# A change to a kernel

A Trainium2 kernel in raw Bass. Each change is traced through the code before it is run; then its result is given, and at the end why.

## The inputs

From the reference program:

~~~python
kernel_name = 'mk_metaformer_d2_conv_nhwc96_4aa879'
~~~

The reference program's inputs, by name, type and shape:

~~~text
x: float32 [16, 64, 64, 96]
L0_conv_W1: float32 [384, 96]
L0_conv_b1: float32 [384]
L0_conv_W2: float32 [96, 384]
L0_conv_b2: float32 [96]
L0_conv_coef: float32 [384, 3]
L0_ffn_W1: float32 [384, 96]
L0_ffn_b1: float32 [384]
L0_ffn_W2: float32 [96, 384]
L0_ffn_b2: float32 [96]
L1_conv_W_in: float32 [384, 96]
L1_conv_conv_w: float32 [192, 3]
L1_conv_conv_b: float32 [192]
L1_conv_W_x: float32 [38, 192]
L1_conv_W_dt: float32 [192, 6]
L1_conv_b_dt: float32 [192]
L1_conv_A_log: float32 [192, 16]
L1_conv_D: float32 [192]
L1_conv_W_out: float32 [96, 192]
L1_ffn_W1: float32 [384, 96]
L1_ffn_b1: float32 [384]
L1_ffn_W2: float32 [96, 384]
L1_ffn_b2: float32 [96]
~~~

## The kernel

This version passes the check below. Parts that the changes do not touch are left out, as marked.

~~~python
from contextlib import ExitStack
import concourse.bass as bass
from concourse import mybir
F32 = mybir.dt.float32
F16 = mybir.dt.float16
BF16 = mybir.dt.bfloat16
E5M2 = mybir.dt.float8e5
ACT = mybir.ActivationFunctionType
ALU = mybir.AluOpType
AX_X = mybir.AxisListType.X
SIDE = 64
C = 96
HID = 384
HB = HID // 128
TOKENS = SIDE * SIDE
BANK = 512
GRID = 100
class Chain:
    def __init__(self, eng, sem):
        self.eng, self.sem, self.base, self.n = eng, sem, 0, 0
    def mark(self, ins):
        ins.then_inc(self.sem, 1)
        self.n += 1
    def wait(self):
        self.eng.wait_ge(self.sem, self.base + self.n)
    def done(self, ins):
        self.mark(ins)
        self.wait()
    def enter(self, i, per):
        self.start = self.base + self.n
        self.per = per
        self.base, self.n = self.start + i * per, 0
    def leave(self, count):
        assert self.n == self.per, (self.n, self.per)
        self.base, self.n = self.start + count * self.per, 0
    def restart(self):
        self.wait()
        self.eng.sem_clear(self.sem)
        self.base = self.n = 0
def conv_layer(nc, x, x_out, w, consts):
    images = x.shape[0]
    PAIRS = images // 2
    STEP_C = 4
    UP_STEPS = C // STEP_C
    GC = 5
    GROUPS = GRID // GC
    GN = GC * GRID
    DN_C = 8
    DN_STEPS = C // DN_C
    PIECES = 4
    ROWS = SIDE // PIECES
    LAST_Q = GROUPS // 2 - 1
    START = GROUPS // 2 - 2 * PIECES
    HALF_H = SIDE // 2
    OUT_STEPS = HALF_H * C // BANK
    EPS = 1e-6
    UP_USES = UP_STEPS // 2
    FINE_USES = GROUPS // 2
    PER_IMAGE = [FINE_USES + OUT_STEPS // 2, FINE_USES, GROUPS, GROUPS, GROUPS,
                 FINE_USES + DN_STEPS // 2, FINE_USES + DN_STEPS // 2, OUT_STEPS // 2]
    FIRST = [UP_USES, UP_USES, 0, 0, 0, 0, 0, 0]
    USES = [first + 2 * per for first, per in zip(FIRST, PER_IMAGE)]
    with ExitStack() as ctx:
        def sb(name, shape, dt=F32):
            return ctx.enter_context(nc.sbuf_tensor("conv_" + name, shape, dt))
        def sem(name):
            return ctx.enter_context(nc.semaphore("conv_" + name))
        ps = ctx.enter_context(nc.psum_tensor("conv_ps", [128, 8, BANK], F32))
        image = sb("image", [128, HALF_H, C])
        raw = sb("raw", [128, SIDE, C])
        normed = sb("normed", [128, C, SIDE])
        squares = sb("squares", [128, ROWS, C])
        wide = sb("wide", [128, GRID, C])
# ... lines 74 to 89 left out
        var_sums = sb("var_sums", [128, SIDE])
        stds = sb("stds", [128, SIDE])
        rstds = sb("rstds", [128, SIDE])
        weights_loaded = sem("weights_loaded")
        const_summed = sem("const_summed")
# ... lines 95 to 98 left out
        raw_loaded = sem("raw_loaded")
        centred = sem("centred")
        squared = sem("squared")
        varied = sem("varied")
        rooted = sem("rooted")
        normed_ready = sem("normed_ready")
        staged_ready = sem("staged_ready")
        slope_ready = sem("slope_ready")
# ... lines 107 to 110 left out
        N_LOADS = 8
        def settle(eng):
            eng.sem_inc(settled, 1)
        def nth(p, k, local):
            return p * USES[k] + local
        def up_use(s):
            return s % 2, s // 2
        def image_use(k, i, local):
            return FIRST[k] + i * PER_IMAGE[k] + local
        def dn_use(i, s):
            k = 5 + s % 2
            return k, image_use(k, i, FINE_USES + s // 2)
        def out_use(i, s):
            return (0, image_use(0, i, FINE_USES + s // 2)) if s % 2 == 0 else (7, image_use(7, i, s // 2))
        def hidden_use(i, q, odd):
            return i * GROUPS + q * 2 + odd
        block = ctx.enter_context(nc.Block())
        @block.sync
        def _(sp):
# ... lines 130 to 132 left out
            sp.dma_start(w1_t[0:C, :], w["w1_t"]).then_inc(weights_loaded, 16)
            sp.dma_start(w1_t[C:C + 1, :], w["b1"].unsqueeze(0)).then_inc(weights_loaded, 16)
            sp.dma_start(w2_t[:], w["w2_t"].rearrange("(j p) c -> p j c", p=128)).then_inc(weights_loaded, 16)
            sp.dma_start(coef[:], w["coef"].rearrange("(j p) k -> p j k", p=128)).then_inc(weights_loaded, 16)
            sp.dma_start(b2_row[:], w["b2"].unsqueeze(0)).then_inc(weights_loaded, 16)
            def load_raw(first):
                for i in range(2):
                    sp.dma_start(raw[64 * i:64 * i + 64, :, :], x[first(i)].rearrange("b h w c -> (b w) h c")
                                 ).then_inc(raw_loaded, 16)
            load_raw(lambda i: slice(i, i + 1))
            sp.wait_ge(const_ready, 1)
            sp.dma_start(narrow[GRID:GRID + 1, :, :], const_row[:].unsqueeze(1).to_broadcast([1, SIDE, C])
                         ).then_inc(const_placed, 16)
            sp.sem_inc(image_stored, 32)
            def halves(t, b):
                return [t[b].rearrange("b (s h) w c -> s (b w) h c", s=2)[s] for s in range(2)]
# ... lines 149 to 171 left out
        def _(dve):
            v = nc.vector
            own = Chain(dve, dve_own)
            for k in (0, 2, 3, 4, 5, 7):
                dve.sem_inc(emptied[k], 1)
            own.mark(v.memset(eps[:], EPS))
            own.done(v.memset(fine[C:C + 1, :, :], 1.0))
            dve.wait_ge(weights_loaded, 16 * N_LOADS)
            dve.wait_ge(const_summed, 1)
            v.tensor_tensor(const_row[:], ps[0:1, 7, 0:C], b2_row[:], ALU.add).then_inc(const_ready, 1)
            def rows_of(t):
                return slice(t * ROWS, (t + 1) * ROWS)
            def centre(p, t):
                rows = rows_of(t)
                if t == 0:
                    dve.wait_ge(raw_loaded, (p + 1) * 32)
                own.done(v.tensor_reduce(sums[:, rows], raw[:, rows, :], AX_X, ALU.add))
                own.done(v.tensor_scalar(means[:, rows], sums[:, rows], 1.0 / C, None, ALU.mult))
                v.tensor_tensor(raw[:, rows, :], raw[:, rows, :],
                                means[:, rows].unsqueeze(2).to_broadcast([128, ROWS, C]),
                                ALU.subtract).then_inc(centred, 1)
            def variance(p, t):
                rows = rows_of(t)
                dve.wait_ge(squared, p * PIECES + t + 1)
                v.tensor_reduce(var_sums[:, rows], squares[:], AX_X, ALU.add).then_inc(varied, 1)
            def scale(p, t):
                rows = rows_of(t)
                dve.wait_ge(rooted, p * PIECES + t + 1)
                own.done(v.reciprocal(rstds[:, rows], stds[:, rows]))
                v.tensor_tensor(normed[:, :, rows].rearrange("w c h -> w h c"), raw[:, rows, :],
                                rstds[:, rows].unsqueeze(2).to_broadcast([128, ROWS, C]),
                                ALU.mult).then_inc(normed_ready, 1)
            def to_fine(p, i, q):
                dve.wait_ge(filled[0], nth(p, 0, image_use(0, i, q)) + 1)
                v.tensor_copy(fine[0:C, 0, :], ps[0:C, 0, 0:GN]).then_inc(emptied[0], 1)
            def polys_of(p, i, q, odd, first=False):
                at = hidden_use(i, q, odd)
                if not first:
                    dve.wait_ge(filled[5 + odd], nth(p, 5 + odd, image_use(5 + odd, i, q)))
                for j in range(HB):
                    dve.wait_ge(slope_ready, (p * 2 * GROUPS + at) * HB + j + 1)
                    v.tensor_tensor(poly[:, odd, j, :], ps[:, 2 + j, 0:GN], slope[:, j, :],
                                    ALU.mult).then_inc(emptied[2 + j], 1)
            def to_mixed(p, i, q):
                dve.wait_ge(filled[5], nth(p, 5, image_use(5, i, q)) + 1)
                v.tensor_copy(mixed[:, :, bass.ds(q * (2 * GC), GC)],
                              ps[0:GRID, 5, 0:GC * C].rearrange("h (w c) -> h c w", w=GC)).then_inc(emptied[5], 1)
            def step(p, i, q):
                to_fine(p, i, q)
                polys_of(p, i, q - 1, 1)
                to_mixed(p, i, q - 1)
                polys_of(p, i, q, 0)
            def body(p, last):
# ... lines 225 to 230 left out
                for i in range(2):
                    to_fine(p, i, 0)
                    polys_of(p, i, 0, 0, True)
                    with_norm = i == 1 and not last
                    with dve.Fori(1, START if with_norm else GROUPS // 2) as q:
                        step(p, i, q)
                    if with_norm:
# ... lines 238 to 263 left out
            with dve.Fori(0, PAIRS - 1) as p:
                own.enter(p, 3 * PIECES)
                body(p, False)
            own.leave(PAIRS - 1)
            body(PAIRS - 1, True)
        @block.scalar
        def _(act):
# ... lines 271 to 274 left out
            def square_of(p, t):
                rows = slice(t * ROWS, (t + 1) * ROWS)
                act.wait_ge(centred, p * PIECES + t + 1)
                s_.activation(squares[:], raw[:, rows, :], ACT.Square).then_inc(squared, 1)
            def root_of(p, t):
                rows = slice(t * ROWS, (t + 1) * ROWS)
                act.wait_ge(varied, p * PIECES + t + 1)
                s_.activation(stds[:, rows], var_sums[:, rows], ACT.Sqrt, bias=eps[:, 0:1],
                              scale=1.0 / C).then_inc(rooted, 1)
            def slopes_of(p, i, q, odd):
                for j in range(HB):
                    act.wait_ge(filled[2 + j], nth(p, 2 + j, hidden_use(i, q, odd)) + 1)
                    s_.activation(slope[:, j, :], ps[:, 2 + j, 0:GN], ACT.Identity, bias=coef[:, j, 1:2],
                                  scale=coef[:, j, 2:3]).then_inc(slope_ready, 1)
            def to_fine(p, i, q):
                act.wait_ge(filled[1], nth(p, 1, image_use(1, i, q)) + 1)
                s_.copy(fine[0:C, 1, :], ps[0:C, 1, 0:GN]).then_inc(emptied[1], 1)
            def to_mixed(p, i, q):
                act.wait_ge(filled[6], nth(p, 6, image_use(6, i, q)) + 1)
                s_.copy(mixed[:, :, bass.ds(q * (2 * GC) + GC, GC)],
                        ps[0:GRID, 6, 0:GC * C].rearrange("h (w c) -> h c w", w=GC)).then_inc(emptied[6], 1)
            def step(p, i, q):
                slopes_of(p, i, q - 1, 1)
                to_fine(p, i, q)
                slopes_of(p, i, q, 0)
                to_mixed(p, i, q - 1)
            def body(p, last):
# ... lines 302 to 307 left out
                for i in range(2):
                    to_fine(p, i, 0)
                    slopes_of(p, i, 0, 0)
                    with_norm = i == 1 and not last
                    with act.Fori(1, START if with_norm else GROUPS // 2) as q:
                        step(p, i, q)
                    if with_norm:
# ... lines 315 to 333 left out
        def _(pool):
            with pool.Fori(0, PAIRS) as p:
                for i in range(2):
                    on = slice(64 * i, 64 * i + 64)
                    with pool.Fori(0, GROUPS // 2) as q:
                        pool.wait_ge(emptied[0], nth(p, 0, UP_USES) + 1)
                        pool.wait_ge(emptied[1], nth(p, 1, UP_USES) + 1)
                        for odd in range(2):
                            pool.wait_ge(filled[odd], nth(p, odd, image_use(odd, i, q)))
                            nc.gpsimd.tensor_copy(staged[on, odd, :, :],
                                                  wide[on, bass.ds(q * (2 * GC) + odd * GC, GC), :]
                                                  ).then_inc(staged_ready, 1)
        @block.tensor
        def _(pe):
# ... lines 348 to 352 left out
            def to_grid(p, i, q, odd):
                on = slice(64 * i, 64 * i + 64)
                pe.wait_ge(staged_ready, (p * 2 + i) * GROUPS + q * 2 + odd + 1)
                pe.wait_ge(emptied[odd], nth(p, odd, image_use(odd, i, q)) + 1)
                for g in range(GC):
                    ins = t.matmul(ps[0:C, odd, g * GRID:(g + 1) * GRID], staged[on, odd, g, :], up_t[on, :],
                                   start=True, stop=True)
                ins.then_inc(filled[odd], 1)
            def hidden(p, i, q, odd):
                pe.wait_ge(emptied[odd], nth(p, odd, image_use(odd, i, q)) + 2)
                for j in range(HB):
                    pe.wait_ge(emptied[2 + j], nth(p, 2 + j, hidden_use(i, q, odd)) + 1)
                    t.matmul(ps[:, 2 + j, 0:GN], w1_t[:, j * 128:(j + 1) * 128], fine[:, odd, :],
                             start=True, stop=True).then_inc(filled[2 + j], 1)
            def mix(p, i, q, odd):
                pe.wait_ge(emptied[4], nth(p, 4, hidden_use(i, q, odd)) + 2)
                pe.wait_ge(emptied[5 + odd], nth(p, 5 + odd, image_use(5 + odd, i, q)) + 1)
                for g in range(GC):
                    for j in range(HB):
                        ins = t.matmul(ps[0:GRID, 5 + odd, g * C:(g + 1) * C], poly[:, odd, j, g * GRID:(g + 1) * GRID],
                                       w2_t[:, j, :], start=j == 0, stop=j == HB - 1)
                ins.then_inc(filled[5 + odd], 1)
            pe.wait_ge(const_ready, 1)
            pe.wait_ge(const_placed, 16)
            with pe.Fori(0, PAIRS) as p:
                pe.wait_ge(normed_ready, (p + 1) * PIECES)
                for s in range(UP_STEPS):
                    k, use = up_use(s)
                    pe.wait_ge(emptied[k], nth(p, k, use) + 1)
                    settle(pe)
                    for g in range(STEP_C):
                        for i in range(2):
                            on = slice(64 * i, 64 * i + 64)
                            ins = t.matmul(ps[on, k, g * GRID:(g + 1) * GRID], normed[on, s * STEP_C + g, :], up_t[on, :],
                                           start=True, stop=True)
                    ins.then_inc(filled[k], 1)
# ... lines 389 to 423 left out
def quantized_mlp(nc, name, x, x_out, w, ident_dram):
    PER = 4
    GROUP = 128 * PER
    tokens = x.shape[0] * TOKENS
    GROUPS = tokens // GROUP
    EPS = 1e-5
    U = 8
    SEED = 2
    T_BANK, H_BANK, O_BANK, STAT_BANK = 0, 2, 5, 7
    x_g = x.rearrange("b h w c -> (b h w) c").rearrange("(g p i) c -> g p i c", p=128, i=PER)
    out_g = x_out.rearrange("b h w c -> (b h w) c").rearrange("(g p i) c -> g p i c", p=128, i=PER)
    with ExitStack() as ctx:
        def sb(label, shape, dt=F32):
            return ctx.enter_context(nc.sbuf_tensor(f"{name}_{label}", shape, dt))
        def sem(label):
            return ctx.enter_context(nc.semaphore(f"{name}_{label}"))
        ps = ctx.enter_context(nc.psum_tensor(f"{name}_ps", [128, 8, BANK], F32))
        tok = sb("tok", [128, U, PER, C])
        normed = sb("normed", [128, 2, PER, C])
        stats = sb("stats", [128, PER, 6])
        moments = ps[:, STAT_BANK, 0:4 * PER].rearrange("p (s i k) -> p s i k", s=2, i=PER)
        rstds = ps[:, STAT_BANK, 4 * PER:5 * PER]
        stds = sb("stds", [128, 2, PER])
        x_q = sb("x_q", [C, 2, GROUP], E5M2)
        h_16 = sb("h_16", [128, 2, HB, GROUP], F16)
# ... lines 449 to 466 left out
        loaded = [sem(f"tokens{s}_loaded") for s in range(U)]
        stored = [sem("even_stored"), sem("odd_stored")]
        moments_ready = sem("moments_ready")
        stds_ready = sem("stds_ready")
        normed_ready = sem("normed_ready")
        transposed = sem("transposed")
        xq_ready = sem("xq_ready")
        hidden_ready = sem("hidden_ready")
        h16_ready = sem("h16_ready")
        hq_ready = sem("hq_ready")
        out_ready = sem("out_ready")
        o16_ready = sem("o16_ready")
        y16_ready = sem("y16_ready")
        result_ready = sem("result_ready")
        dve_own = sem("dve_own")
        block = ctx.enter_context(nc.Block())
        def over_steps(eng, step):
            for g in range(U):
                step(0, g, g)
            with eng.Fori(1, GROUPS // U - 1) as q:
                for k in range(U):
                    step(q, k, None)
            for g in range(GROUPS - U, GROUPS + 3):
                step(0, g, g)
        def has(g, lag):
            return g is None or 0 <= g - lag < GROUPS
        @block.sync
        def _(sp):
            for to, of in ((w1_f[:], w["w1_t"]), (w2_f[:], w["w2_t"].rearrange("(j p) c -> p j c", p=128)),
                           (b1_f[:], w["b1"].rearrange("(j p) -> p j", p=128)),
                           (b2_f[:], w["b2"].partition_broadcast(128)), (ident[:], ident_dram)):
                sp.dma_start(to, of, allow_slow_non_contiguous=True).then_inc(weights_loaded, 16)
            def load(q, k):
                g, s = q * U + k, k % U
                sp.dma_start(tok[:, s, :, :], x_g[bass.ds(g, 1)].rearrange("g p i c -> (g p) i c")).then_inc(loaded[s], 16)
            def store(q, k):
                g, s = q * U + k, k % U
                sp.wait_ge(result_ready, g + 1 + SEED)
                sp.dma_start(out_g[bass.ds(g, 1)].rearrange("g p i c -> (g p) i c"), tok[:, s, :, :]).then_inc(stored[s % 2], 16)
            def before():
                for k in range(U):
                    load(0, k)
            def body(q, k):
                store(q, k)
                sp.wait_ge(stored[(k - 1) % 2], (q * (U // 2) + (k + 1) // 2) * 16)
                load(q, k + U - 1)
            before()
            store(0, 0)
            last = GROUPS - U
            turns = last // U
            with sp.Fori(0, turns) as q:
                for k in range(1, U + 1):
                    body(q, k)
            for k in range(1, 1 + last % U):
                body(turns, k)
            for g in range(last + 1, GROUPS):
                store(0, g)
            for s in range(2):
                sp.wait_ge(stored[s], GROUPS // 2 * 16)
        @block.vector
        def _(dve):
            v = nc.vector
            own = Chain(dve, dve_own)
            own.mark(v.memset(eps[:], EPS))
            dve.sem_inc(hq_ready, SEED)
            dve.wait_ge(weights_loaded, 5 * 16)
            v.tensor_copy(w1_q[:], w1_f[:], saturate=False).then_inc(weights_ready, 1)
            v.tensor_copy(w2_q[:], w2_f[:], saturate=False).then_inc(weights_ready, 1)
            own.mark(v.tensor_copy(b1_8[:], b1_f[:], saturate=False))
            own.done(v.tensor_copy(b2_8[:], b2_f[:], saturate=False))
            own.mark(v.tensor_copy(b1_q[:], b1_8[:]))
            v.tensor_copy(b2_q[:], b2_8[:]).then_inc(weights_ready, 1)
            own.wait()
            def statistics(q, k):
                g, s = q * U + k, k % U
                dve.wait_ge(loaded[s], (q + k // U + 1) * 16)
                for i in range(PER):
                    own.mark(v.bn_stats(stats[:, i, :], tok[:, s, i, :]))
                own.wait()
                for i in range(PER):
                    ins = v.bn_aggr(moments[:, s % 2, i, :], stats[:, i, :])
                    own.mark(ins) if i < PER - 1 else ins.then_inc(moments_ready, 1)
                dve.wait_ge(moments_ready, g + 1)
            def normalize(q, k):
                g, s = q * U + k, k % U
                dve.wait_ge(stds_ready, g + 1)
                own.done(v.reciprocal(rstds[:], stds[:, s % 2, :]))
                for i in range(PER):
                    ins = v.scalar_tensor_tensor(normed[:, s % 2, i, :], tok[:, s, i, :], moments[:, s % 2, i, 0:1],
                                                 rstds[:, i:i + 1].to_broadcast([128, C]), ALU.subtract, ALU.mult)
                    own.mark(ins) if i < PER - 1 else ins.then_inc(normed_ready, 1)
            def relu(q, k):
                g, s = q * U + k, k % U
                dve.wait_ge(h16_ready, (g + 1) * HB)
                dve.wait_ge(hq_ready, g + SEED)
                for j in range(HB):
                    own.mark(v.tensor_scalar(r_16[:, j, :], h_16[:, s % 2, j, :], b1_q[:, j:j + 1], 0.0, ALU.add, ALU.max))
                own.wait()
                dve.wait_ge(o16_ready, g + 1)
                v.tensor_copy(h_q[:, s % 2, :, :], r_16[:], saturate=False).then_inc(hq_ready, 1)
            for g in range(2):
                statistics(0, g)
                normalize(0, g)
                own.restart()
            def step(q, k, g):
                own.restart()
                if has(g, -2):
                    statistics(q, k + 2)
                if has(g, 1):
                    relu(q, k - 1)
                if has(g, -2):
                    normalize(q, k + 2)
            over_steps(dve, step)
        @block.scalar
        def _(act):
            s_ = nc.scalar
            def root(q, k):
                g, s = q * U + k, k % U
                act.wait_ge(moments_ready, g + 1)
                s_.activation(stds[:, s % 2, :], moments[:, s % 2, :, 1], ACT.Sqrt, bias=eps[:, 0:1]).then_inc(stds_ready, 1)
            def to_h16(q, k, j):
                g = q * U + k
                if j == 0:
                    act.wait_ge(hq_ready, g + 1)
                act.wait_ge(hidden_ready, g * HB + j + 1)
                s_.copy(h_16[:, k % 2, j, :], ps[:, H_BANK + j, :]).then_inc(h16_ready, 1)
            def quantize(q, k):
                s = k % U
                s_.activation(x_q[:, s % 2, :], ps[0:C, T_BANK + s % 2, :], ACT.Copy, saturate=False).then_inc(xq_ready, 1)
            def to_o16(q, k):
                g, s = q * U + k, k % U
                act.wait_ge(y16_ready, g + 1)
                act.wait_ge(out_ready, g + 1)
                s_.copy(o_16[:, s % 2, :, :], ps[:, O_BANK + s % 2, 0:PER * C].rearrange("p (i c) -> p i c", i=PER)
                        ).then_inc(o16_ready, 1)
            act.sem_inc(o16_ready, SEED)
            root(0, 0)
            root(0, 1)
            act.wait_ge(transposed, 1)
            quantize(0, 0)
            def step(q, k, g):
                if has(g, -2):
                    root(q, k + 2)
                if has(g, 0):
                    to_h16(q, k, 0)
                    if has(g, -1):
                        quantize(q, k + 1)
                    to_h16(q, k, 1)
                    to_h16(q, k, 2)
                if has(g, 2):
                    to_o16(q, k - 2)
            over_steps(act, step)
        @block.gpsimd
        def _(pool):
            def add(q, k):
                g, s = q * U + k, k % U
                pool.wait_ge(o16_ready, g + 1 + SEED)
                pool.wait_ge(result_ready, g + 1)
                nc.gpsimd.tensor_tensor(y_16[:, s % 2, :, :], o_16[:, s % 2, :, :],
                                        b2_q[:].unsqueeze(1).to_broadcast([128, PER, C]), ALU.add).then_inc(y16_ready, 1)
                pool.wait_ge(y16_ready, g + 1 + SEED)
                nc.gpsimd.tensor_tensor(tok[:, s, :, :], tok[:, s, :, :], y_16[:, s % 2, :, :],
                                        ALU.add).then_inc(result_ready, 1)
            pool.sem_inc(result_ready, SEED)
            pool.sem_inc(y16_ready, SEED)
            pool.wait_ge(weights_ready, 3)
            with pool.Fori(0, GROUPS // U) as q:
                for k in range(U):
                    add(q, k)
        @block.tensor
        def _(pe):
            t = nc.tensor
            def transpose(q, k):
                s = k % U
                for i in range(PER):
                    ins = t.transpose(ps[0:C, T_BANK + s % 2, i * 128:(i + 1) * 128], normed[:, s % 2, i, :], ident[:])
                ins.then_inc(transposed, 1)
            def first(q, k):
                s = k % U
                for j in range(HB):
                    t.matmul(ps[:, H_BANK + j, :], w1_q[:, j * 128:(j + 1) * 128], x_q[:, s % 2, :],
                             start=True, stop=True).then_inc(hidden_ready, 1)
            def second(q, k):
                s = k % U
                for i in range(PER):
                    for j in range(HB):
                        ins = t.matmul(ps[:, O_BANK + s % 2, i * C:(i + 1) * C], h_q[:, s % 2, j, i * 128:(i + 1) * 128],
                                       w2_q[:, j, :], start=j == 0, stop=j == HB - 1)
                ins.then_inc(out_ready, 1)
            pe.wait_ge(weights_loaded, 5 * 16)
            pe.wait_ge(weights_ready, 3)
            pe.wait_ge(normed_ready, 1)
            transpose(0, 0)
            def step(q, k, g):
# ... lines 661 to 667 left out
                if has(g, -1):
                    pe.wait_ge(normed_ready, at + 2)
                    transpose(q, k + 1)
                if has(g, 0):
# ... lines 672 to 677 left out
def mamba_layer(nc, x, x_out, w, ident_dram, bc_rows):
    images = x.shape[0]
    PAIRS = images // 2
    T = BANK
    CHUNKS = TOKENS // T
    PER = T // 128
    D = 192
    JB = D // 64
    N = 16
    R = 6
    TAPS = 3
    HALO = TAPS - 1
    EPS = 1e-6
    COUNT = PAIRS * CHUNKS
    SLOTS = 4
    IN_ORDER = (0, 3, 1, 4, 2, 5)
    STATES = 8
    C_SLOTS = 4
    DVE_J = 2
    SPREADS = 4 * 16
    SEED = 2
# ... lines 699 to 701 left out
    with ExitStack() as ctx:
        def sb(label, shape, dt=F32):
            return ctx.enter_context(nc.sbuf_tensor(f"mamba_{label}", shape, dt))
        def sem(label):
            return ctx.enter_context(nc.semaphore(f"mamba_{label}"))
        ps = ctx.enter_context(nc.psum_tensor("mamba_ps", [128, 8, BANK], F32))
        B_BANK, DECAY_BANK, BANK_7 = 3, 4, 7
        tok = sb("tok", [128, SLOTS, 2, PER, C])
        normed = sb("normed", [128, 2, PER, C])
        stats = sb("stats", [128, 2 * PER, 6])
        moments = sb("moments", [128, 2 * PER, 2])
        var_eps = sb("var_eps", [128, 2 * PER])
        log_var = sb("log_var", [128, 2 * PER])
        guess = sb("guess", [128, 2 * PER])
        newton = sb("newton", [128, 2 * PER])
        rstds = sb("rstds", [128, 2 * PER])
        shift = sb("shift", [128, 2 * PER])
        u_t = sb("u_t", [C, 2, HALO + T])
# ... lines 720 to 763 left out
        rstds_ready = sem("rstds_ready")
        normed_ready = sem("normed_ready")
        transposed = sem("transposed")
        tail_saved = sem("tail_saved")
# ... lines 768 to 816 left out
        LOADED = 16 * len(loads)
        block = ctx.enter_context(nc.Block())
        def fresh(n):
            return (n % CHUNKS + CHUNKS - 1) // CHUNKS
        def over_chunks(eng, body, tail=1):
            body(0, True, False)
            with eng.Fori(1, COUNT - tail) as n:
                body(n, False, False)
            for n in range(COUNT - tail, COUNT):
                body(n, False, n == COUNT - 1)
        def slot(tile, k, count):
            return tile[:, bass.ds(k % count, 1)]
        def wait_past(eng, sem, value):
            if not isinstance(value, int) or value > 0:
                eng.wait_ge(sem, value)
        def settle(eng):
            eng.sem_inc(settled, 1)
        def spread_of(m, b, what):
            return spread[:, bass.ds(m % 2, 1), b, what, :, :].rearrange("p s j t -> p (s j) t")
        @block.sync
        def _(sp):
# ... lines 838 to 840 left out
            def address(n, b):
                return bass.ds(n + n // CHUNKS * CHUNKS + b * CHUNKS, 1)
            def load(n):
                for b in range(2):
                    sp.dma_start(slot(tok, n, SLOTS)[:, :, b, :, :], x_c[address(n, b)]
                                 .rearrange("g p i c -> p g i c")).then_inc(tokens_loaded, 16)
            def store(n):
                sp.wait_ge(result_ready, n * 2 + 2 + SEED)
                for b in range(2):
                    sp.dma_start(out_c[address(n, b)].rearrange("g p i c -> p g i c"),
                                 slot(tok, n, SLOTS)[:, :, b, :, :]).then_inc(stored, 16)
            def store_bc(m):
                sp.wait_ge(dbc_ready, m + 1)
                sp.dma_start(bc_rows[bass.ds(m % 2, 1)].rearrange("s r t -> (s r) t"), dbc[0:4 * N, :]
                             ).then_inc(bc_stored, 16)
            def row_of(m, i, first, q):
                at = first + i % 2 * N + i // 2 * 2 + q
                return bc_rows[bass.ds(m % 2, 1)].rearrange("s r t -> (s r) t")[at:at + 1, :].to_broadcast([64, T])
            def load_b(m, i):
                for q in range(2):
                    sp.dma_start(b_all[64 * q:64 * q + 64, i % C_SLOTS, :], row_of(m, i, 0, q)
                                 ).then_inc(b_loaded[i % C_SLOTS], 16)
            def load_c(m, i):
                for q in range(2):
                    sp.dma_start(c_all[64 * q:64 * q + 64, i % C_SLOTS, :], row_of(m, i, 2 * N, q)
                                 ).then_inc(c_loaded[i % C_SLOTS], 16)
            def spread_out(m, j):
                sp.wait_ge(delta_ready, m * JB + j + 1)
                sp.wait_ge(dx_ready, m * JB + j + 1)
                for b in range(2):
                    for q in range(2):
                        sp.dma_start(spread[64 * q:64 * q + 64, bass.ds(m % 2, 1), b, :, j, :]
                                     .rearrange("p s a t -> p (s a) t"),
                                     raw[64 * b:64 * b + 64, :, j, :]).then_inc(spread_loaded[j], 16)
# ... lines 875 to 917 left out
        def _(dve):
# ... lines 919 to 927 left out
            for j in range(JB):
                v.tensor_scalar(d_diag[:, j, :], ident[:], d_skip[:, j:j + 1], None, ALU.mult).then_inc(weights_ready, 1)
            for k in range(TAPS):
                v.tensor_tensor(w_taps[:, k, :], w_in[:, 0:D], conv_w[:, k, :], ALU.mult).then_inc(weights_ready, 1)
            dve.wait_ge(a_ready, 1)
            for q in range(2):
                on = slice(64 * q, 64 * q + 64)
                v.tensor_scalar(a_neg[on, :, :], a_exp[on, :, :].rearrange("p j (h q) -> p q j h", q=2)[:, q],
                                -1.0, None, ALU.mult).then_inc(weights_ready, 1)
            dve.wait_ge(weights_ready, 2 + JB + TAPS)
            def tokens_of(m):
                return slot(tok, m, SLOTS).rearrange("p s b i c -> p (s b i) c")
            def statistics(m):
                dve.wait_ge(tokens_loaded, (m + 1) * 32)
                for i in range(2 * PER):
                    ins = v.bn_stats(stats[:, i, :], tokens_of(m)[:, i, :])
                ins.then_inc(stats_ready, 1)
                dve.wait_ge(stats_ready, m + 1)
                settle(dve)
                for i in range(2 * PER):
                    ins = v.bn_aggr(moments[:, i, :], stats[:, i, :])
                ins.then_inc(moments_ready, 1)
            def inflow_of(n, i):
                u = n * N + i
                if i == 0:
                    for j in range(DVE_J):
                        dve.wait_ge(spread_loaded[j], (n + 1) * SPREADS)
                wait_past(dve, state_ready, (u - 1) * JB)
                dve.wait_ge(b_copied, u + 1)
                v.tensor_tensor(inflow[:, i % 2, 0:DVE_J, :], spread_of(n, i % 2, 1)[:, 0:DVE_J, :],
                                ps[:, B_BANK, :].unsqueeze(1).to_broadcast([128, DVE_J, T]),
                                ALU.mult).then_inc(inflow_ready, 1)
            def scan(n, i, prepare):
                u = n * N + i
                wait_past(dve, part_summed, (u - STATES) // 2 + 1 if isinstance(u, int)
                          else n * (N // 2) + (i - STATES) // 2 + 1)
                dve.wait_ge(decay_ready, u + 1)
                dve.wait_ge(inflow_ready, u + 1)
                for j in range(JB):
# ... lines 967 to 971 left out
                    v.tensor_tensor_scan(state[:, i % STATES, j, :], ps[:, DECAY_BANK + j, :], inflow[:, i % 2, j, :],
                                         start, ALU.mult, ALU.add).then_inc(state_ready, 1)
            def to_dx(m, j):
                dve.wait_ge(delta_ready, m * JB + j + 1)
                v.tensor_tensor(raw[:, 1, j, :], ps[:, BANK_7, :], xc[:, j, :], ALU.mult).then_inc(dx_ready, 1)
            def to_gated(n):
                dve.wait_ge(gate_ready, n + 1)
                dve.wait_ge(part_summed, (n + 1) * (N // 2))
                v.tensor_tensor(gated[:], ps[:, 0:JB, :], slot(gate, n, 2).rearrange("p s j t -> p (s j) t"),
                                ALU.mult).then_inc(gated_ready, 1)
            def to_result(n, half):
                dve.wait_ge(projected, n * 2 + half + 1)
                out = slot(tok, n, SLOTS)[:, :, :, 2 * half:2 * half + 2, :].rearrange("p s b i c -> p (s b) i c")
                v.tensor_tensor(out, out, ps[:, BANK_7, 0:4 * C].rearrange("p (i b c) -> p b i c", i=2, b=2),
                                ALU.add).then_inc(result_ready, 1)
# ... lines 987 to 1011 left out
        def _(act):
# ... lines 1013 to 1016 left out
            def guess_root(m):
                act.wait_ge(var_ready, m + 1)
                s_.activation(log_var[:], var_eps[:], ACT.Ln).then_inc(log_var_ready, 1)
                act.wait_ge(log_var_ready, m + 1)
                s_.activation(guess[:], log_var[:], ACT.Exp, scale=-0.5).then_inc(guess_ready, 1)
            def normalize(m):
                act.wait_ge(rstds_ready, m + 1)
                wait_past(act, transposed, m * 2)
                settle(act)
                tokens = slot(tok, m, SLOTS).rearrange("p s b i c -> p (s b i) c")
                for i in range(2 * PER):
                    ins = s_.activation(normed[:].rearrange("p b i c -> p (b i) c")[:, i, :], tokens[:, i, :],
                                        ACT.Identity, bias=shift[:, i:i + 1], scale=rstds[:, i:i + 1])
                ins.then_inc(normed_ready, 1)
            def to_u(m, b):
                act.wait_ge(transposed, m * 2 + b + 1)
                if b == 0:
                    s_.copy(u_tail[:, 1, :, :], u_t[:, :, T:T + HALO]).then_inc(tail_saved, 1)
                    act.wait_ge(tail_saved, m + 1)
                    s_.copy(u_t[:, :, 0:HALO], u_tail[:, bass.ds(fresh(m), 1), :, :].rearrange("c s b h -> c (s b) h"))
                s_.copy(u_t[:, b, HALO:HALO + T].rearrange("c (p i) -> c i p", i=PER),
                        ps[0:C, BANK_7, :].rearrange("c (i p) -> c i p", i=PER)).then_inc(u_ready[b], 1)
            def to_raw(m, at):
                act.wait_ge(raw_summed, m * 2 * JB + at + 1)
                k = IN_ORDER[at]
                bias = conv_b[:, k:k + 1] if k < JB else 0.0
                s_.activation(raw[:, k // JB, k % JB, :], ps[:, BANK_7, :], ACT.Identity, bias=bias).then_inc(raw_read, 1)
            def silus(m):
                act.wait_ge(raw_read, (m + 1) * 2 * JB)
                wait_past(act, skipped, m)
                s_.activation(xc[:], raw[:, 0, :, :], ACT.Silu).then_inc(xc_ready, 1)
                s_.activation(slot(gate, m, 2).rearrange("p s j t -> p (s j) t"), raw[:, 1, :, :], ACT.Silu
                              ).then_inc(gate_ready, 1)
                nc.scalar.preload_act_table_set("natural_log_exp_and_others")
            def to_dbc(m):
                act.wait_ge(dbc_summed, m + 1)
                s_.copy(dbc[:], ps[0:4 * N + 2 * R, BANK_7, :]).then_inc(dbc_ready, 1)
            def to_v(m, j):
                if j == 0:
                    act.wait_ge(gate_ready, m + 1)
                act.wait_ge(v_summed, m * JB + j + 1)
                s_.activation(pos[:, j, :], ps[:, BANK_7, :], ACT.Relu, bias=b_dt[:, j:j + 1])
                s_.activation(logs[:, j, :], ps[:, BANK_7, :], ACT.Abs, bias=b_dt[:, j:j + 1]).then_inc(v_read, 1)
            def to_e(m, js, count):
                act.wait_ge(v_read, m * JB + js.stop)
                s_.activation(e[:, js, :], logs[:, js, :], ACT.Exp, scale=-1.0).then_inc(e_ready, 1)
            def to_log(m, js, count):
                act.wait_ge(e_ready, m * 2 + count)
                s_.activation(logs[:, js, :], e[:, js, :], ACT.Ln, bias=1.0)
                s_.activation(back[:, js, :], e[:, js, :], ACT.Identity, bias=1.0).then_inc(one_ready, 1)
            def to_back(m, js, count):
                act.wait_ge(one_ready, m * 2 + count)
                s_.activation(back[:, js, :], back[:, js, :], ACT.Identity, bias=1.0, scale=-1.0).then_inc(terms_ready, 1)
            def to_delta(m, j):
                act.wait_ge(delta_summed, m * JB + j + 1)
                s_.copy(pos[:, j, :], ps[:, BANK_7, :]).then_inc(delta_ready, 1)
            def copy_b(n, i):
                u = n * N + i
                act.wait_ge(b_loaded[i % C_SLOTS], (n * (N // C_SLOTS) + i // C_SLOTS + 1) * 32)
                wait_past(act, inflow_ready, u)
                s_.copy(ps[:, B_BANK, :], b_all[:, i % C_SLOTS, :]).then_inc(b_copied, 1)
            def decay_of(n, i):
                u = n * N + i
                for j in range(JB):
                    if i == 0:
                        act.wait_ge(spread_loaded[j], (n + 1) * SPREADS)
                        settle(act)
                    if j != 1:
                        wait_past(act, state_ready, (u - 1) * JB + max(2, j + 1))
                        settle(act)
                    ins = s_.activation(ps[:, DECAY_BANK + j, :], spread_of(n, i % 2, 0)[:, j, :],
                                        ACT.Exp, scale=a_neg[:, j, i // 2:i // 2 + 1])
                ins.then_inc(decay_ready, 1)
# ... lines 1090 to 1171 left out
        def _(pool):
# ... lines 1173 to 1175 left out
            def variances(m):
                pool.wait_ge(moments_ready, m + 1)
                settle(pool)
                g_.tensor_scalar(var_eps[:], moments[:, :, 1], 1.0, EPS, ALU.mult, ALU.add).then_inc(var_ready, 1)
            def refine(m):
                pool.wait_ge(guess_ready, m + 1)
                steps = m * 5 + 1
                g_.tensor_tensor(newton[:], guess[:], guess[:], ALU.mult).then_inc(newton_ready, 1)
                pool.wait_ge(newton_ready, steps + 1)
                g_.tensor_tensor(newton[:], newton[:], var_eps[:], ALU.mult).then_inc(newton_ready, 1)
                pool.wait_ge(newton_ready, steps + 2)
                settle(pool)
                g_.tensor_scalar(newton[:], newton[:], 0.5, -1.5, ALU.mult, ALU.add).then_inc(newton_ready, 1)
                pool.wait_ge(newton_ready, steps + 3)
                g_.tensor_tensor(newton[:], newton[:], guess[:], ALU.mult).then_inc(newton_ready, 1)
                pool.wait_ge(newton_ready, steps + 4)
                settle(pool)
                g_.tensor_scalar(rstds[:], newton[:], -1.0, 0.0, ALU.mult, ALU.add).then_inc(newton_ready, 1)
                g_.tensor_tensor(shift[:], moments[:, :, 0], newton[:], ALU.mult).then_inc(rstds_ready, 1)
            def inflow_of(n, i):
                u = n * N + i
                if i < 2:
                    pool.wait_ge(spread_loaded[DVE_J], (n + 1) * SPREADS)
                pool.wait_ge(b_loaded[i % C_SLOTS], (n * (N // C_SLOTS) + i // C_SLOTS + 1) * 32)
                settle(pool)
                g_.tensor_tensor(inflow[:, i % 2, DVE_J:JB, :].rearrange("p j t -> p (j t)"),
                                 spread_of(n, i % 2, 1)[:, DVE_J, :], b_all[:, i % C_SLOTS, :],
                                 ALU.mult).then_inc(inflow_2_ready, 1)
            variances(0)
            refine(0)
# ... lines 1206 to 1209 left out
            def body(n, first, last):
                more = not (isinstance(n, int) and n + 2 >= COUNT)
                for i in range(N):
                    u = n * N + i
                    pool.wait_ge(state_ready, (u + 1) * JB)
                    g_.tensor_tensor(carry[:, 1, i, :], state[:, i % STATES, :, T - 1], ones[:],
                                     ALU.mult).then_inc(carry_saved, 1)
                    pool.wait_ge(carry_saved, u + 1)
                    settle(pool)
                    pool.wait_ge(c_loaded[i % C_SLOTS], (n * (N // C_SLOTS) + i // C_SLOTS + 1) * 32)
                    g_.tensor_tensor(state[:, i % STATES, :, :], state[:, i % STATES, :, :],
                                     c_all[:, i % C_SLOTS, :].unsqueeze(1).to_broadcast([128, JB, T]),
                                     ALU.mult).then_inc(part_ready, 1)
                    if i < N - 2:
                        inflow_of(n, i + 2)
# ... lines 1225 to 1232 left out
        def _(pe):
            t = nc.tensor
            pe.wait_ge(weights_ready, 2 + JB + TAPS)
            def transpose(m, b):
                if b == 0:
                    pe.wait_ge(normed_ready, m + 1)
                    if not (isinstance(m, int) and m <= 2):
                        pe.wait_ge(result_ready, m * 2 - 2)
                    wait_past(pe, delta_ready, m * JB)
                    wait_past(pe, dx_ready, m * JB)
                else:
                    pe.wait_ge(u_ready[0], m + 1)
                for i in range(PER):
                    ins = t.transpose(ps[0:C, BANK_7, i * 128:(i + 1) * 128], normed[:, b, i, :], ident[:])
                ins.then_inc(transposed, 1)
            def project_in(m, at):
                k = IN_ORDER[at]
                if at == 0:
                    pe.wait_ge(u_ready[0], m + 1)
                    pe.wait_ge(u_ready[1], m + 1)
                else:
                    pe.wait_ge(raw_read, m * 2 * JB + at)
                j = k % JB
                for b in range(2):
                    rows = slice(64 * b, 64 * b + 64)
                    if k < JB:
                        for tap in range(TAPS):
                            ins = t.matmul(ps[rows, BANK_7, :], w_taps[:, tap, j * 64:(j + 1) * 64],
                                           u_t[:, b, tap:tap + T], start=tap == 0, stop=tap == TAPS - 1)
                    else:
                        ins = t.matmul(ps[rows, BANK_7, :], w_in[:, D + j * 64:D + (j + 1) * 64],
                                       u_t[:, b, HALO:HALO + T], start=True, stop=True)
                ins.then_inc(raw_summed, 1)
            def project_dbc(m):
                pe.wait_ge(xc_ready, m + 1)
                pe.wait_ge(raw_read, (m + 1) * 2 * JB)
                for j in range(JB):
                    ins = t.matmul(ps[0:4 * N + 2 * R, BANK_7, :], w_x[:, j, :], xc[:, j, :],
                                   start=j == 0, stop=j == JB - 1)
                ins.then_inc(dbc_summed, 1)
            def project_v(m, j):
                if j == 0:
                    pe.wait_ge(dbc_ready, m + 1)
                else:
                    pe.wait_ge(v_read, m * JB + j)
                t.matmul(ps[:, BANK_7, :], w_dt[4 * N:4 * N + 2 * R, j, :], dbc[4 * N:4 * N + 2 * R, :],
                         start=True, stop=True).then_inc(v_summed, 1)
            def sum_delta(m, j):
                pe.wait_ge(terms_ready, m * 2 + min(j, 1) + 1)
                if j == 0:
                    pe.wait_ge(v_read, (m + 1) * JB)
                else:
                    pe.wait_ge(delta_ready, m * JB + j)
                    pe.wait_ge(dx_ready, m * JB + j)
                for at, term in enumerate((pos, logs, e, back)):
                    ins = t.matmul(ps[:, BANK_7, :], ident[:], term[:, j, :], start=at == 0, stop=at == 3)
                ins.then_inc(delta_summed, 1)
            def skip(n):
                wait_past(pe, gated_ready, n)
                for j in range(JB):
                    ins = t.matmul(ps[:, j, :], d_diag[:, j, :], xc[:, j, :], start=True, stop=False)
                ins.then_inc(skipped, 1)
            def accumulate(n, pair):
                pe.wait_ge(part_ready, n * N + pair * 2 + 2)
                for j in range(JB):
                    for b in range(2):
                        ins = t.matmul(ps[64 * b:64 * b + 64, j, :], fold[:], state[:, (pair * 2 + b) % STATES, j, :],
                                       start=False, stop=pair == N // 2 - 1)
                ins.then_inc(part_summed, 1)
            def project_out(n, half):
                pe.wait_ge(gated_ready, n + 1)
                for i in range(2):
                    for j in range(JB):
                        ins = t.matmul(ps[:, BANK_7, i * 2 * C:(i + 1) * 2 * C],
                                       gated[:, j, :].rearrange("d (p i) -> d i p", i=PER)[:, 2 * half + i, :],
                                       w_out[:, j, :], start=j == 0, stop=j == JB - 1)
                ins.then_inc(projected, 1)
# ... lines 1310 to 1321 left out
            def body(n, first, last):
                more = not (isinstance(n, int) and n + 2 >= COUNT)
                for i in range(N):
# ... lines 1325 to 1348 left out
                    if i == 8 and not first:
                        if last:
                            pe.wait_ge(result_ready, n * 2)
                        else:
                            pe.wait_ge(v_read, (n + 2) * JB)
                        project_out(n - 1, 0)
# ... lines 1355 to 1360 left out
                    if i == 12 and not first:
                        if last:
                            pe.wait_ge(result_ready, n * 2 + 1)
                        else:
                            pe.wait_ge(delta_ready, (n + 2) * JB)
                            pe.wait_ge(dx_ready, (n + 2) * JB)
# ... lines 1367 to 1380 left out
def kernel(**inputs):
# ... lines 1382 to 1386 left out
    def given(name, a):
        a = np.ascontiguousarray(a)
        arrays["in_" + name] = a
        return nc.dram_tensor("in_" + name, a.shape, mybir.dt.from_np(a.dtype), kind="ExternalInput").ap()
# ... lines 1391 to 1402 left out
    def mlp(layer):
        a = {k: np.asarray(inputs[f"L{layer}_ffn_{k}"]) for k in ("W1", "b1", "W2", "b2")}
        return {"w1_t": given(f"mlp{layer}_w1_t", a["W1"].T), "b1": given(f"mlp{layer}_b1", a["b1"]),
                "w2_t": given(f"mlp{layer}_w2_t", a["W2"].T), "b2": given(f"mlp{layer}_b2", a["b2"])}
# ... lines 1407 to 1410 left out
    for key, name in names.items():
        a = np.asarray(inputs["L1_conv_" + name])
        mamba[key] = given("mamba_" + key, a.T if key.endswith("_t") and key != "b_dt" else a)
    ident = given("ident", np.eye(128, dtype=np.float32))
    mid = [nc.dram_tensor(f"x{i}", tuple(x.shape), F32, kind="Internal").ap() for i in (1, 2, 3)]
    bc_rows = nc.dram_tensor("bc_rows", (2, 64, BANK), F32, kind="Internal").ap()
    out = nc.dram_tensor("out", tuple(x.shape), F32, kind="ExternalOutput").ap()
# ... lines 1418 to 1423 left out
~~~

## The check

Each version is built for the chip and then run in the instruction-level simulator with its race detector on. The run must end, and the outputs must be finite and agree with the reference within bounds. A version can fail by a data race, a semaphore race, a deadlock, NaN or inf, wrong values, a read of memory that it has not written, or a refusal by the build. The simulator fills memory that was never written with NaN and refuses most reads of bytes that still belong to an earlier tile. The race detector takes semaphore waits and drains, with what follows from them, as order. Queue order serves between TensorE's matmuls and transposes, except in the row-tile case below; on another engine it does not order a compute instruction's write after an earlier compute instruction's read, whatever the distance. It also counts as data races, when nothing orders them, two engines on one PSUM bank and 32-partition quadrant, reads included; two matmuls from different row tiles of one tiling mode into one bank and quadrant; and two Pool instructions in which different Q7 cores both read or both write the same 16 partitions, the cores being counted from each operand's start partition. A wait on an engine's compute instruction covers its earlier compute instructions. Most reads of SBUF or PSUM bytes last written under another tensor's name are refused, padding included.

## Change 1, to the kernel above

~~~diff
--- before.py
+++ after.py
@@ -550,11 +550,11 @@
             def normalize(q, k):
                 g, s = q * U + k, k % U
                 dve.wait_ge(stds_ready, g + 1)
-                own.done(v.reciprocal(rstds[:], stds[:, s % 2, :]))
-                for i in range(PER):
-                    ins = v.scalar_tensor_tensor(normed[:, s % 2, i, :], tok[:, s, i, :], moments[:, s % 2, i, 0:1],
-                                                 rstds[:, i:i + 1].to_broadcast([128, C]), ALU.subtract, ALU.mult)
-                    own.mark(ins) if i < PER - 1 else ins.then_inc(normed_ready, 1)
+                own.mark(v.reciprocal(rstds[:], stds[:, s % 2, :]))
+                own.done(v.tensor_tensor(normed[:, s % 2, :, :], tok[:, s, :, :],
+                                         moments[:, s % 2, :, 0].unsqueeze(2).to_broadcast([128, PER, C]), ALU.subtract))
+                v.tensor_tensor(normed[:, s % 2, :, :], normed[:, s % 2, :, :],
+                                rstds.unsqueeze(2).to_broadcast([128, PER, C]), ALU.mult).then_inc(normed_ready, 1)
             def relu(q, k):
                 g, s = q * U + k, k % U
                 dve.wait_ge(h16_ready, (g + 1) * HB)
~~~

### Trace

1. The diff has one hunk, in `normalize` of the quantized MLP's vector block.
   - The reciprocal goes from `own.done` to `own.mark`.
   - Four `scalar_tensor_tensor` calls (three `own.mark`, the last `normed_ready`) become two `tensor_tensor` calls. A subtract goes into `normed[:, s % 2]` with `own.done`, then an in-place multiply increments `normed_ready`.
   - Touched: SBUF `tok`, `normed`, `stds`; PSUM bank 7 (`moments` columns 0..15, `rstds` columns 16..19); semaphores `dve_own` and `normed_ready`.

2. Shapes. `moments[:, s % 2, :, 0]` is [128,4] with step 2, broadcast to [128,4,96]. `rstds` is the slice `ps[:, STAT_BANK, 16:20]`, already an access pattern, so `rstds.unsqueeze(2)` has the same form as `means[:, rows].unsqueeze(2)`. `normed[:, s % 2, :, :]` and `tok[:, s, :, :]` are [128,4,96]. All agree.

3. Operand legality. Each new instruction has one SBUF and one PSUM tensor input. The Trainium skill's PSUM page allows VectorE at most one tensor input from PSUM, so both conform. The outputs are fp32 in SBUF, and all operands start at partition 0, so no quadrant mismatch arises.

4. Does dropping the wait after the reciprocal leave a stale `rstds`? The subtract reads only `tok` and `moments`, disjoint from columns 16..19. `own.done` on the subtract then waits for base + n, which includes the reciprocal's increment. The multiply reads `rstds` after that wait. It also reads `normed` as the subtract left it, covered by the same wait. The VectorE page's warning on same-engine read-after-write is therefore met for both values.

5. Is the in-place multiply safe? Output and in0 are the same pattern, element for element. `normed_ready` is incremented by the multiply, after the subtract has completed, so PE's `wait_ge(normed_ready, at + 2)` still sees finished data, and one increment per group remains.

6. Counts on `dve_own`. A full step now marks bn_stats 4, bn_aggr 3, relu 3, normalize 2, which is 12; before it was 14. `own.restart()` opens every step, waits for the Python count and clears. Unrolled step g=7 leaves 12, and k=7 in the loop leaves 12, so the wait built for k=0 fits both the first trip (q=1) and later ones. The first unrolled step after the loop also expects 12. Step 0 has no relu and leaves 9, and step 1 is unrolled after it. In the prologue each group leaves 4+3+2=9 and restarts; group 0 additionally carries the setup marks. Every increment is awaited before the clear.

7. Who orders the next reciprocal's write of `rstds` after the multiply's read, now that the multiply carries no own mark? The next normalize always follows its own `statistics`, whose `own.wait()` awaits bn_stats instructions issued after that multiply. A wait on an engine's compute instruction covers its earlier compute instructions, so the read is ordered. Prologue groups 0 and 1 have the same sequence.

8. Write of `normed` against PE's earlier transpose. For group g+2, the slot was last read by transpose(g).
   - Step 0, group 2: `stds_ready` 3 comes from root(2), issued after `act.wait_ge(transposed, 1)`. That covers transpose(0).
   - Step 1, group 3, slot 1: relu(0) waits `h16_ready` 3, which follows `hidden_ready` of group 0. The printed PE step puts transpose(1) ahead of the `has(g, 0)` block. The hidden matmuls' call is left out, but it was needed equally before, and the new first write still follows both relu and the `stds_ready` wait.
   - A middle step has the same chain. The last normalize is at g = GROUPS-3, also with relu present.
   The write has not moved ahead of any of these waits.

9. Bank 7 across engines. ACT's root(g+2) reads it after `moments_ready` g+3. DVE does only SBUF relu work until `stds_ready` g+3, then runs all three instructions. The next root needs `moments_ready` from a later bn_aggr, whose completion covers the multiply. ACT and DVE do not meet there, and the overlap of reciprocal and subtract is on one engine.

10. `stds[:, s % 2]` is rewritten by root two groups later, after two further bn_aggr completions; that orders it after the reciprocal. The subtract is now the last normalize read of `tok`. It precedes `normed_ready`, on which the path to Pool's update of the slot depends.

11. Values. Subtract then multiply is the same order as the fused instruction, and the intermediate is kept in fp32. The E5M2 rounding downstream receives effectively the same numbers.

12. Weighing: no fault was found. The riskiest new access is the multiply's read of `rstds` and `normed`, closed by `own.done` on the subtract, whose count includes the reciprocal. The multiply's unmarked read of `rstds` is closed by `own.wait()` in `statistics`. The forecast is a pass.

Verdict before the run: it passes the check (chance of passing: 95 in 100).

### Result

The version passed the check.

## Why change 1 passed

A near version failed with a data race:

~~~text
PsumBankConflict: PSUM bank conflict (core 0): Activation READ(mlp0_ps) and the earlier DVE READ(mlp0_ps) both use PSUM bank 7, partitions 0-31, and nothing orders them: the earlier instruction is DVE instruction #1779 and engine Activation is only synchronized with DVE instructions through #1778.
Prior Instruction I-3264 : DVE TensorTensor wait:S[mlp0_moments_ready]>=1 out=[dt.float32@mlp0_normed_set:[[768, 128], [1, 384]]] in=[dt.float32@mlp0_tok_set:[[3072, 128], [1, 384]], dt.float32@mlp0_ps_set+3584:[[4096, 128], [2, 4], [0, 96]]] op=AluOpType.subtract  update:S[mlp0_dve_own]++1
[cut]
~~~

From that version to this one:

~~~diff
--- before.py
+++ after.py
@@ -550,9 +550,8 @@
             def normalize(q, k):
                 g, s = q * U + k, k % U
-                centred = v.tensor_tensor(normed[:, s % 2, :, :], tok[:, s, :, :],
-                                          moments[:, s % 2, :, 0].unsqueeze(2).to_broadcast([128, PER, C]), ALU.subtract)
-                own.mark(centred)
                 dve.wait_ge(stds_ready, g + 1)
-                own.done(v.reciprocal(rstds[:], stds[:, s % 2, :]))
+                own.mark(v.reciprocal(rstds[:], stds[:, s % 2, :]))
+                own.done(v.tensor_tensor(normed[:, s % 2, :, :], tok[:, s, :, :],
+                                         moments[:, s % 2, :, 0].unsqueeze(2).to_broadcast([128, PER, C]), ALU.subtract))
                 v.tensor_tensor(normed[:, s % 2, :, :], normed[:, s % 2, :, :],
                                 rstds.unsqueeze(2).to_broadcast([128, PER, C]), ALU.mult).then_inc(normed_ready, 1)
~~~

In `normalize`, the new subtract reads `moments` in PSUM bank 7, and ACT's `root` reads the same bank for its `Sqrt`. The line that keeps them apart is `dve.wait_ge(stds_ready, g + 1)`. `root(g)` increments `stds_ready` on completion, so reciprocal, subtract and multiply all start after that read. The next root waits for `moments_ready` from a later `bn_aggr`, whose completion covers these three.

The near version issued the subtract above that wait. Its message shows DVE's subtract waiting only for `mlp0_moments_ready` >= 1, the increment that also releases `root(0, 0)`. Activation was synchronized only through #1778, while the subtract was #1779. The Activation instruction is cut from the message; it is likely `root(0, 0)`. Moving the subtract below the wait removes the overlap.

The deciding rule, two engines on one bank and quadrant with reads included, comes from the check and the message. The Trainium skill's PSUM page also measures ScalarE-read with VectorE-read as a collision on trn2.

The dropped wait after the reciprocal is harmless. The subtract does not read `rstds`, and `own.done` on the subtract waits for both before the multiply.

The trace in hindsight. The forecast was right, and step 9 decided it: DVE stays off bank 7 until `stds_ready`, and the next root needs a later `bn_aggr`. Step 12 ranked the multiply's operands as the riskiest access, while the near run shows the subtract against `root` to be the tighter one. The recount agrees: 4 + 3 + 3 + 2 = 12 marks per full step, 14 before, 9 without relu; relu(0) waits `h16_ready` 3. Step 8 rests partly on the left-out PE lines, as it says. The pass settles, for the simulator, the doubts about in-place use, counts and the unmarked multiply.

To carry over. When a fused VectorE instruction is split and a piece reads PSUM, check that each piece stays below the wait that ends another engine's read of the same bank, even if its own data is ready earlier. Then check that a later completion orders that engine's next read after the last piece.
